# A change to a kernel

A Trainium2 kernel in raw Bass. Each change is traced through the code before it is run; then its result is given, and at the end why.

## The inputs

From the reference program:

~~~python
kernel_name = 'mk_perceiver_d2_seqx_r4_4dc64f'
~~~

The reference program's inputs, by name, type and shape:

~~~text
x: float32 [16, 64, 256]
ctx_1024: float32 [16, 1601, 256]
L0_xattn_Wq: float32 [256, 256]
L0_xattn_bq: float32 [256]
L0_xattn_Wk: float32 [256, 256]
L0_xattn_bk: float32 [256]
L0_xattn_Wv: float32 [256, 256]
L0_xattn_bv: float32 [256]
L0_attn_in_proj_w: float32 [1024, 256]
L0_attn_in_proj_b: float32 [1024]
L0_attn_conv_w: float32 [512, 1, 4]
L0_attn_conv_b: float32 [512]
L0_attn_x_proj_w: float32 [48, 512]
L0_attn_dt_proj_w: float32 [512, 16]
L0_attn_dt_proj_b: float32 [512]
L0_attn_A_log: float32 [512, 16]
L0_attn_D_param: float32 [512]
L0_attn_out_proj_w: float32 [256, 512]
L0_attn_out_proj_b: float32 [256]
L0_ffn_W_fc: float32 [1024, 256]
L0_ffn_W_proj: float32 [256, 1024]
L1_xattn_Wq: float32 [256, 256]
L1_xattn_bq: float32 [256]
L1_xattn_Wk: float32 [256, 256]
L1_xattn_bk: float32 [256]
L1_xattn_Wv: float32 [256, 256]
L1_xattn_bv: float32 [256]
L1_xattn_Wo: float32 [256, 256]
L1_xattn_bo: float32 [256]
L1_attn_Wq: float32 [256, 256]
L1_attn_bq: float32 [256]
L1_attn_Wk: float32 [256, 256]
L1_attn_bk: float32 [256]
L1_attn_Wv: float32 [256, 256]
L1_attn_bv: float32 [256]
L1_attn_Wo: float32 [256, 256]
L1_attn_bo: float32 [256]
L1_attn_Wtq: float32 [2, 256]
L1_attn_btq: float32 [2]
L1_attn_Wfq: float32 [256, 2]
L1_attn_bfq: float32 [256]
L1_ffn_gate_w: float32 [256, 8]
L1_ffn_gate_b: float32 [8]
L1_ffn_w1: float32 [8, 256, 256]
L1_ffn_b1: float32 [8, 256]
L1_ffn_w2: float32 [8, 256, 256]
L1_ffn_b2: float32 [8, 256]
~~~

## The kernel

This version passes the check below. Parts that the changes do not touch are left out, as marked.

~~~python
from contextlib import ExitStack
import numpy as np
import concourse.bass as bass
from concourse import mybir
F32 = mybir.dt.float32
F32R = mybir.dt.float32r
BF16 = mybir.dt.bfloat16
U32 = mybir.dt.uint32
ALU = mybir.AluOpType
ACT = mybir.ActivationFunctionType
AX = mybir.AxisListType
P = 128
B, L, D = 16, 64, 256
LK = 1601
TOK = B * L
TILES = TOK // P
KD = D // P
HALF = 512
# ... lines 19 to 25 left out
CH = DI // P
FF = 1024
FM = FF // P
H, DH = 16, 16
HG = P // DH
# ... lines 31 to 44 left out
    def sb(name, shape, dt=F32):
        return ctx.enter_context(nc.sbuf_tensor(name, shape, dt))
    def ps(name, shape=(P, HALF), dt=F32):
        return ctx.enter_context(nc.psum_tensor(name, list(shape), dt))
    def sem(name):
        return ctx.enter_context(nc.semaphore(name))
# ... lines 51 to 58 left out
        sb, ps, sem = tools(nc, ctx)
# ... lines 60 to 127 left out
def project_in(e, k, n, dst):
    c, h = n % CH, n // CH % 2
    at = (n // (2 * CH) * CH + c) * P
# ... lines 131 to 138 left out
def cross_attention(nc, k, loads):
    scale = 1.0 / float(D) ** 0.5
    with ExitStack() as ctx:
        sb, ps, sem = tools(nc, ctx)
        qT = k.xn[:, :, :].rearrange("p t d -> p (t d)").rearrange("p (c n) -> p c n", c=KD)
# ... lines 144 to 153 left out
        on = sb("on", [P, D])
        onT = sb("onT", [P, KD, P])
        S = ps("S", [P, 4 * HALF])
# ... lines 157 to 163 left out
        s_sc = sem("a_sc")
# ... lines 165 to 173 left out
        s_oe = sem("a_oe")
# ... lines 175 to 189 left out
        bank = [S[:, i * HALF:(i + 1) * HALF] for i in range(4)]
# ... lines 191 to 197 left out
        def _(e):
# ... lines 199 to 201 left out
            for i in range(2, TILES + 1):
                if i < TILES:
                    e.wait_ge(s_sc, i - 1)
# ... lines 205 to 210 left out
        def _(e):
            e.wait_ge(k.s_w0, k.n_w0)
            def project(half):
                for n in range(4 * half, 4 * half + 4):
                    part, m, h = pblocks[n]
                    if n >= 2:
                        e.wait_ge(s_pe, n if n % 4 == 2 else n - 1)
                    w, src = ((k.wq0, k.xT), (k.wk0T, qT))[part]
# ... lines 219 to 236 left out
            def scores(i):
                r = i % 2
                e.wait_ge(s_dT[r], 16 * (i // 2 + 1))
                e.wait_ge(s_ex, i)
                for c, w in enumerate(SC_W):
                    for kt in range(KD):
                        for b in range(2):
                            q = i * P + 64 * b
                            j = e.matmul(S[64 * b:64 * b + 64, c * HALF:c * HALF + w], qkT[:, kt, q:q + 64],
                                         cT[r][:, b, kt, c * HALF:c * HALF + w], start=kt == 0, stop=kt == 1)
                j.then_inc(s_sc, 1)
# ... lines 248 to 265 left out
            def project_out(i):
                e.wait_ge(s_oe, i + 1)
# ... lines 268 to 270 left out
            def turn_normed(n):
                dst = (bank[0], bank[1], tps[0], tps[1])[n]
# ... lines 273 to 319 left out
        def _(e):
            def move(half):
                for n in range(4 * half, 4 * half + 4):
                    part, m, h = pblocks[n]
# ... lines 324 to 340 left out
            def move_normed(n):
                e.wait_ge(s_tn, n + 1)
                src = (bank[0], bank[1], tps[0][:, :], tps[1][:, :])[n]
                e.activation(k.xT[:, :, 2 * n * P:(2 * n + 2) * P].rearrange("p c (u n) -> p c u n", u=2),
                             src.rearrange("p (u c n) -> p c u n", u=2, c=KD), ACT.Copy).then_inc(s_xT, 1)
# ... lines 346 to 348 left out
            for i in range(1, TILES + 2):
                if i >= 2:
# ... lines 351 to 353 left out
                    e.activation(onT[:, :, :], X[:, 0:D].rearrange("p (c n) -> p c n", c=KD), ACT.Copy
                                 ).then_inc(s_oe, 1)
# ... lines 356 to 370 left out
        def _(e):
# ... lines 372 to 374 left out
            def scale_qbk(half):
                at = slice(4 * half, 4 * half + 4)
                e.wait_ge(s_qb, half + 1)
                e.tensor_scalar(qbk[:, at], X[:, at], scale, None, ALU.mult).then_inc(s_q0, 1)
            def evacuate(i, g):
# ... lines 380 to 383 left out
                rows = n_keys(c0)
                e.tensor_copy(pT[0:rows, c0:c0 + n, :],
                              tps[g % 2][0:rows, 0:n * P].rearrange("p (c n) -> p c n", n=P)).then_inc(s_te, 1)
            def maximum(i):
                e.wait_ge(s_sc, i + 1)
                e.reduce_max(mx[:, :], S[:, 0:LK], AX.X).then_inc(s_m1, 1)
# ... lines 390 to 451 left out
def load_states(e, m, g):
    h = UNITS[2 * g // DS][0]
    n = 2 * g % DS
    rows = m.b_dram[h, n:n + 2, :].rearrange("n t -> (n t)")
    e.dma_start(m.bs[g % SLOTS][:, :, :].rearrange("p n t -> p (n t)"),
                rows.unsqueeze(0).to_broadcast([P, 2 * HALF])).then_inc(m.s_bs[g % SLOTS], 16)
def mamba(nc, k, m, loads):
    with ExitStack() as ctx:
        sb, ps, sem = tools(nc, ctx)
        NB = 3
        Q = 2 * P
# ... lines 463 to 467 left out
        S = [k.xn[:, 4:8, :].rearrange("p t d -> p (t d)")] + [k.w_in[:, i, :] for i in range(2)]
# ... lines 469 to 471 left out
        T = ps("T", [P, 2 * HALF])
# ... lines 473 to 486 left out
        s_z = sem("n_z")
# ... lines 488 to 574 left out
        def _(e):
            by_batch = lambda a: a.rearrange("p (b l) -> p b l", l=L)[:, :, 1:L]
# ... lines 577 to 586 left out
            def silu_u(n):
                c, h = n % CH, n // CH
                e.wait_ge(s_cv, 4 * n + 4)
                e.activation(m.u[:, c, h * HALF:(h + 1) * HALF].rearrange("p (b l) -> p b l", l=L),
# ... lines 591 to 632 left out
            for part in (halves[0][:, 0:2, :], halves[0][:, 2:4, :], halves[1]):
                e.activation(part, part, ACT.Ln, bias=1.0).then_inc(s_fa, 1)
# ... lines 635 to 650 left out
            def weigh(s, b):
# ... lines 652 to 654 left out
                for q in (2 * b, 2 * b + 1):
                    if q < 3 or not on_dve(s):
                        i = e.activation(weighed[s % 2][:, q * Q:(q + 1) * Q], T[:, q * Q:(q + 1) * Q], ACT.Copy,
                                         scale=c_of(s, q))
                i.then_inc((s_e0, s_e1)[b], 1)
            def keep_sum(u, b):
# ... lines 661 to 665 left out
                w = slice(0, 2 * Q) if b == 0 else slice(2 * Q, 3 * Q)
                e.activation(ysb[:, w], Y[:, w], ACT.Copy).then_inc(s_yc, 1)
            e.wait_ge(s_z, 2)
# ... lines 669 to 671 left out
            e.activation(CT[:, :, :], T[:, 0:TILES * 2 * DS].rearrange("p (t n) -> p t n", n=2 * DS), ACT.Copy
# ... lines 673 to 688 left out
        def _(e):
            def convolve(n):
                c, r = n % CH, n % 2
                x = xb(k, n).rearrange("p (b l) -> p b l", l=L)
# ... lines 693 to 696 left out
                for j in range(KC):
# ... lines 698 to 700 left out
                    else:
                        e.wait_ge(s_cv, 4 * n + j)
                        e.scalar_tensor_tensor(acc4[r][:, :, j:L], x[:, :, 0:L - j], tap, acc4[r][:, :, j:L],
                                               ALU.mult, ALU.add).then_inc(s_cv, 1)
            def keep_rows(h):
                hs = slice(h * HALF, (h + 1) * HALF)
# ... lines 707 to 714 left out
            def add_parts(c):
                e.wait_ge(s_fa, ac_at["ln", c // 2])
                hs = slice(0, HALF)
# ... lines 718 to 728 left out
            for c in range(CH):
                i = e.tensor_scalar(m.diagD[:, c, :], k.ident[:, :], col(k, "dpar", c), None, ALU.mult)
# ... lines 731 to 734 left out
            e.tensor_tensor(k.x[:, :, :], k.x[:, :, :],
                            rowvec(k, "outb").unsqueeze(1).to_broadcast([P, TILES, D]), ALU.add)
# ... lines 737 to 739 left out
            for r in range(2):
                e.memset(A[r].rearrange("p (b l) -> p b l", l=L)[:, :, 0], 0.0).then_inc(s_z, 1)
# ... lines 742 to 748 left out
            e.wait_ge(s_z, 2)
            def scan(s):
# ... lines 751 to 754 left out
                e.tensor_tensor_scan(S[s % NS], A[s % 2][:, :], dbu[s % NB][:, :, :].rearrange("p c n -> p (c n)"),
                                     0.0, ALU.mult, ALU.add).then_inc(s_h, 1)
            def weigh(s):
# ... lines 758 to 761 left out
                src = T[:, 3 * Q:4 * Q]
                if n == 0:
                    i = e.tensor_scalar(acc[u % 2][:, :], src, c_of(s, 3), None, ALU.mult)
                else:
                    e.wait_ge(s_q, dve_before(s))
                    i = e.scalar_tensor_tensor(acc[u % 2][:, :], src, c_of(s, 3), acc[u % 2][:, :], ALU.mult, ALU.add)
# ... lines 768 to 775 left out
            def gate(u, j):
# ... lines 777 to 780 left out
                dst = k.gated[:, 2 * cp + j, :] if h else g
                e.tensor_tensor(dst, T[:, b * HALF:(b + 1) * HALF], g, ALU.mult).then_inc(s_yg, 1)
# ... lines 783 to 803 left out
        def _(e):
            def open_sum(u, b):
# ... lines 806 to 808 left out
                for q in (2 * b, 2 * b + 1):
                    for j in range(2):
                        c, t = 2 * cp + j, (4 * h + q) * P
                        e.matmul(Y[:, q * Q + j * P:q * Q + (j + 1) * P], m.u[:, c, t:t + P], m.diagD[:, c, :],
                                 start=q == 2 * b and j == 0, stop=False, skip_group_check=True)
            def turn(s, b):
# ... lines 815 to 825 left out
                for q in (2 * b, 2 * b + 1):
                    for j in range(2):
                        i = e.transpose(T[:, q * Q + j * P:q * Q + (j + 1) * P],
                                        S[s % NS][:, j * HALF + q * P:j * HALF + (q + 1) * P], k.ident[:, :])
                i.then_inc(s_t, 1)
            def add(s, b):
# ... lines 832 to 835 left out
                w = slice(2 * b * Q, (3 if b and on_dve(s) else 2 * b + 2) * Q)
                e.matmul(Y[:, w], k.ident[:, :], weighed[s % 2][:, w], start=False, stop=True, skip_group_check=True
                         ).then_inc(s_y, 1)
            def turn_sum(u, j):
# ... lines 840 to 842 left out
                for q in range(4):
                    i = e.transpose(T[:, b * HALF + q * P:b * HALF + (q + 1) * P], ysb[:, q * Q + j * P:q * Q + (j + 1) * P],
                                    k.ident[:, :])
                i.then_inc(s_tt, 1)
            def out_proj(t):
                for c in range(CH):
                    i = e.matmul(out(t, 1), m.sres[:, c, t * P:(t + 1) * P], k.w_out[:, c, :],
                                 start=c == 0 and t % 2 == 0, stop=True, skip_group_check=True)
# ... lines 851 to 894 left out
            for t in range(TILES):
                i = e.transpose(T[:, t * 2 * DS:(t + 1) * 2 * DS], m.bc[32:64, t * P:(t + 1) * P], k.ident[32:64, 32:64])
# ... lines 897 to 915 left out
            e.wait_ge(s_q, dve_before(STEPS))
            for j in range(2):
                turn_sum(len(UNITS) - 1, j)
# ... lines 919 to 924 stand in the diff
    scale = float(DH) ** -0.5
    with ExitStack() as ctx:
        sb, ps, sem = tools(nc, ctx)
# ... lines 928 to 940 left out
        s_fa = sem("f_act")
        s_fv = sem("f_dve")
        mv2 = sb("mv2", [P, TILES, 2])
        veps2 = sb("veps2", [P, TILES])
        sd2 = sb("sd2", [P, TILES])
# ... lines 946 to 955 stand in the diff
        spent = k.gated[:, :, :].rearrange("p c n -> p (c n)")
        nv = 2 * H * DV
        v2 = [spent[:, i * nv:(i + 1) * nv].rearrange("p (h b u d) -> p h b u d", b=2, u=2, d=DV) for i in range(2)]
        ri = sb("hri", [P, H])
        on = sb("hon", [P, D])
# ... lines 961 to 965 left out
        S = [ps(f"hS{i}", [P, 2 * HALF]) for i in range(2)]
        T = [ps(f"hT{i}") for i in range(2)]
        O = ps("hO")
        X = ps("hX")
        s_z = sem("h_z")
        s_pj = sem("h_pj")
        s_b = sem("h_b")
        s_cs = sem("h_cs")
        s_sn = sem("h_sn")
# ... lines 975 to 981 stand in the diff
        s_ex = sem("h_ex")
        s_tp = sem("h_tp")
        s_te = sem("h_te")
# ... lines 985 to 989 left out
        s_oe = sem("h_oe")
# ... lines 991 to 1000 left out
        fp = [S[0][:, i * HALF:(i + 1) * HALF] for i in range(2)]
        yp = [S[1][:, i * HALF:(i + 1) * HALF] for i in range(2)]
        normed = (T[0], X, O, T[1])
# ... lines 1004 to 1006 left out
        pe_steps = [("out", 2), ("t2", 0), ("t2", 1), ("out", 3), *fc(0), ("t2", 2), ("t2", 3), ("cb", 0), ("kp", 0),
                    ("vp", 0), ("pr", 0), ("cb", 1), *fc(1), ("kp", 1), ("vp", 1), ("pr", 1), *fc(2), ("t3", 0), ("pr", 2),
                    *fc(3), ("t3", 1), ("pr", 3), ("kp", 2), ("vp", 2), ("t3", 2), ("kp", 3), ("vp", 3), ("t3", 3)]
        ac_steps = [("r2", 0), ("r2", 1), ("x2", 0), ("x2", 1), ("r2", 2), ("r2", 3), *sq(0), ("x2", 2), ("x2", 3), ("cv", 0),
# ... lines 1011 to 1017 left out
        made = {"pe": 0, "ac": 0, "ve": 0}
# ... lines 1019 to 1032 left out
        def _(e):
# ... lines 1034 to 1037 left out
            ac = lambda *name: e.wait_ge(s_fa, ac_at[name])
            ve = lambda *name: e.wait_ge(s_fv, ve_at[name])
            def out_proj(g):
                bank = normed[g]
                for u in range(2):
                    t = 2 * g + u - HT
                    for c in range(CH):
                        j = e.matmul(bank[:, u * D:(u + 1) * D], k.gated[:, c, t * P:(t + 1) * P], k.w_out[:, c, :],
                                     start=c == 0, stop=c == CH - 1)
                done(j, "out", g)
            def turn_normed2(q):
                ve("xn2", q)
                for u in range(2):
                    for c in range(KD):
                        j = e.transpose(normed[q][:, (2 * u + c) * P:(2 * u + c + 1) * P],
                                        k.xn[:, 2 * q + u, c * P:(c + 1) * P], k.ident[:, :])
                done(j, "t2", q)
            def turn_value_bias():
                ac("x2", 1)
                for c in range(KD):
                    j = e.transpose(X[:, c * P:(c + 1) * P], rowvec(k, "bv4")[:, c * P:(c + 1) * P], k.ident[:, :])
                done(j, "cb", 0)
            def project_value_bias():
                ac("cv", 0)
# ... lines 1062 to 1064 left out
            def first_layer(q):
                tok = slice(q * QT, (q + 1) * QT)
                ac("x2", q)
                for n in range(FM // 2):
                    p = q * (FM // 2) + n
                    if p >= 2:
                        ac("re", p - 2)
# ... lines 1072 to 1077 left out
            def second_layer(q):
                ac("sq", 4 * q + 3)
                if q >= 2:
                    ac("y", q - 2)
# ... lines 1082 to 1086 left out
            def keys_and_values(p):
                if p == 0:
                    ac("x2", 2)
                else:
                    ve("k", p - 1)
                    ac(*(("v", 0), ("x3", 1), ("x3", 2))[p - 1])
                for i, bank, name in ((1, O, "kp"), (2, T[0], "vp")):
# ... lines 1094 to 1099 left out
            def turn_normed3(q):
                ve("xn3", q)
                ac(*(("v", 1), ("x3", 0), ("v", 2), ("v", 3))[q])
                if q == 3:
                    e.wait_ge(s_te, 4)
                for t in (2 * q, 2 * q + 1):
                    for c in range(KD):
                        j = e.transpose(T[0][:, (2 * (t % 2) + c) * P:(2 * (t % 2) + c + 1) * P],
                                        k.xn[:, t, c * P:(c + 1) * P], k.ident[:, :])
                done(j, "t3", q)
            def project(t):
                ac("x3", t // 2)
                if t >= 1:
                    e.wait_ge(s_b, t)
                else:
                    ve("cvec", 0)
                if t >= LEAD + 3:
                    e.wait_ge(s_xa, t - LEAD - 2)
# ... lines 1118 to 1145 stand in the diff
                                 skip_group_check=True)
                j.then_inc(s_sc, 1)
            def turn(t, g):
                e.wait_ge(s_ex, t + 1)
                if 2 * t + g:
                    e.wait_ge(s_te, 2 * t + g)
                if g == 0:
                    ac(*(("v", 3), ("v", 3), ("x3", 3))[min(t, 2)])
                for u in range(4):
                    h = 2 * (4 * g + u)
                    j = e.transpose(T[0][:, u * P:(u + 1) * P], sm[t % 2][:, h:h + 2, :].rearrange("p h n -> p (h n)"),
                                    k.ident[:, :])
                j.then_inc(s_tp, 1)
            def weigh(t):
# ... lines 1160 to 1166 left out
                    for h in range(4 * g, 4 * g + 4):
                        for b in range(2):
                            j = e.matmul(O[64 * b:64 * b + 64, 2 * h * DV:2 * (h + 1) * DV], pT[:, h, 64 * b:64 * b + 64],
                                         v2[t % 2][:, h, b, :, :].rearrange("p u d -> p (u d)"), start=True, stop=True)
# ... lines 1171 to 1177 stand in the diff
                    e.wait_ge(s_xe, min(t - 4, 2))
                for g in range(KD):
                    j = e.transpose(T[1][:, g * P:(g + 1) * P], on[:, g * P:(g + 1) * P], k.ident[:, :])
                j.then_inc(s_ot, 1)
            def project_out(t):
                e.wait_ge(s_oe, t + 1)
                e.wait_ge(s_b, min(t + LEAD + 3, TILES))
# ... lines 1185 to 1189 left out
            def turn_normed(n):
                e.wait_ge(s_xn, 2 * n + 2)
                if n < 3:
                    e.wait_ge(s_oe, min(5 + n, TILES))
                if n >= 1:
                    e.wait_ge(s_xe, n)
                for t in (2 * n, 2 * n + 1):
                    for c in range(KD):
                        j = e.transpose(T[1][:, (2 * (t % 2) + c) * P:(2 * (t % 2) + c + 1) * P],
                                        k.xn[:, t, c * P:(c + 1) * P], k.ident[:, :])
                j.then_inc(s_tx, 1)
            def step(i):
                if tile(i):
                    scores(i)
                if tile(i - 1):
                    turn(i - 1, 0)
                if tile(i + LEAD):
                    project(i + LEAD)
                if tile(i - 2):
                    turn_out(i - 2)
# ... lines 1210 to 1218 stand in the diff
                    turn_normed(i - 6)
            out_proj(2)
            turn_normed2(0)
            turn_normed2(1)
# ... lines 1223 to 1230 left out
            first_layer(1)
            keys_and_values(1)
            second_layer(1)
            first_layer(2)
# ... lines 1235 to 1248 stand in the diff
            step(1)
            step(2)
            turn_normed3(3)
            for i in range(3, TILES + 2):
# ... lines 1253 to 1256 left out
        def _(e):
            done = lambda ins, *name: mark(ins, ac_at, "ac", s_fa, *name)
            pe = lambda *name: e.wait_ge(s_fp, pe_at[name])
            ve = lambda *name: e.wait_ge(s_fv, ve_at[name])
            def root2(q):
                ts = slice(2 * q, 2 * q + 2)
                ve("ep2", q)
                done(e.activation(sd2[:, ts], veps2[:, ts], ACT.Sqrt), "r2", q)
            def move_turned2(q):
                pe("t2", q)
                done(e.activation(k.xT[:, :, 2 * q * P:(2 * q + 2) * P].rearrange("p c (u n) -> p c u n", u=2),
                                  normed[q][:, :].rearrange("p (u c n) -> p c u n", u=2, c=KD), ACT.Copy), "x2", q)
# ... lines 1269 to 1279 left out
            def move_y(q):
                pe("pr", q)
                if q >= 2:
                    e.wait_ge(s_d, OPS * (q - 1))
# ... lines 1284 to 1290 stand in the diff
            def root3(q):
                ts = slice(2 * q, 2 * q + 2)
                ve("ep3", q)
                done(e.activation(sd3[:, ts], veps3[:, ts], ACT.Sqrt), "r3", q)
            def move_normed3(q):
                pe("t3", q)
                done(e.activation(k.xT[:, :, 2 * q * P:(2 * q + 2) * P].rearrange("p c (u n) -> p c u n", u=2),
                                  T[0][:, :].rearrange("p (u c n) -> p c u n", u=2, c=KD), ACT.Copy), "x3", q)
            def spread_values(t):
# ... lines 1300 to 1302 left out
                for u in range(2):
                    rows = slice(64 * u, 64 * u + 64)
                    for b in range(2):
                        src = (k.vx if b == u else k.vs)[rows, t, :, :].rearrange("p (h w) d -> p h w d", w=2)
                        j = e.activation(v2[t % 2][rows, :, b, u, :], src[:, :, u, :], ACT.Copy)
                j.then_inc(s_v2, 1)
            def move_turned(t, g):
# ... lines 1310 to 1312 left out
                e.activation(pT[:, 4 * g:4 * g + 4, :], T[0][:, :].rearrange("p (u n) -> p u n", n=P), ACT.Copy
                             ).then_inc(s_te, 1)
            def move_out(t):
                e.wait_ge(s_ot, t + 1)
# ... lines 1317 to 1331 stand in the diff
            def root(h):
                hs = slice(HT * h, HT * (h + 1))
                e.wait_ge(s_ln, 3 * h + 2)
                e.activation(sd[:, hs], veps[:, hs], ACT.Sqrt).then_inc(s_sd, 1)
            def move_normed(n):
                e.wait_ge(s_tx, n + 1)
                e.activation(k.xT[:, :, 2 * n * P:(2 * n + 2) * P].rearrange("p c (u n) -> p c u n", u=2),
                             T[1][:, :].rearrange("p (u c n) -> p c u n", u=2, c=KD), ACT.Copy).then_inc(s_xe, 1)
            def step(i):
                if tile(i - 1):
                    move_turned(i - 1, 0)
                if tile(i - 2):
                    move_out(i - 2)
# ... lines 1345 to 1351 stand in the diff
                    exponentials(i)
                if i == 5:
                    root(0)
                if i in (6, 7):
# ... lines 1356 to 1366 left out
            done(e.activation(bvT[:, :, :], X[:, 0:D].rearrange("p (c n) -> p c n", c=KD), ACT.Copy), "cv", 0)
# ... lines 1368 to 1370 left out
            move_values(1)
            root3(0)
            move_y(1)
            squares(2)
# ... lines 1375 to 1387 stand in the diff
            step(1)
            root3(3)
            step(2)
# ... lines 1391 to 1393 left out
            root(1)
            move_normed(2)
            move_normed(3)
# ... lines 1397 to 1402 stand in the diff
            hd = DH // 2
            sn = [k.trig[:, 1, i * hd:(i + 1) * hd].unsqueeze(1).to_broadcast([P, 2 * H, hd]) for i in range(2)]
            e.wait_ge(k.s_w4, k.n_w4)
            def sines(t):
                e.wait_ge(s_b, t + 1)
                e.wait_ge(s_fv, ve_at["k", t // 2])
                if t >= 2:
# ... lines 1410 to 1434 stand in the diff
            cs = k.trig[:, 0, :].unsqueeze(1).to_broadcast([P, 2 * H, DH])
            e.wait_ge(k.s_w4, k.n_w4)
            pe = lambda *name: e.wait_ge(s_fp, pe_at[name])
            ac = lambda *name: e.wait_ge(s_fa, ac_at[name])
# ... lines 1439 to 1449 left out
            def deviations2(q):
                ts = slice(2 * q, 2 * q + 2)
# ... lines 1452 to 1458 left out
            def normalise2(q):
                ts = slice(2 * q, 2 * q + 2)
                ac("r2", q)
# ... lines 1462 to 1467 left out
            def spike(q, part):
                n = OPS * q + (6 if part else 0)
# ... lines 1470 to 1476 left out
                if part == 0:
                    ac("y", q)
                for s in ((1, 2), (3, 4))[part]:
# ... lines 1480 to 1487 left out
                if part:
# ... lines 1489 to 1494 left out
            def deviations3(q):
                ts = slice(2 * q, 2 * q + 2)
# ... lines 1497 to 1502 left out
            def normalise3(q):
                ts = slice(2 * q, 2 * q + 2)
                ac("r3", q)
# ... lines 1506 to 1512 left out
                done(e.tensor_tensor(k.x[:, ts, :], k.x[:, ts, :], cvec[:, :].unsqueeze(1).to_broadcast([P, 2, D]), ALU.add),
                     "cx", q)
            def keys(p):
                pe("kp", p)
                done(e.tensor_tensor(k.qkb[:, 2 * p:2 * p + 2, H:2 * H, :], O[:, :].rearrange("p (u h d) -> p u h d", u=2, d=DH),
                                     rowvec(k, "bk4").rearrange("p (h d) -> p h d", d=DH).unsqueeze(1).to_broadcast(
                                         [P, 2, H, DH]), ALU.add), "k", p)
            def queries(t):
                e.wait_ge(s_pj, t + 1)
                e.tensor_tensor(k.qkb[:, t, 0:H, :], X[:, D:2 * D].rearrange("p (h d) -> p h d", d=DH), bias, ALU.add
                                ).then_inc(s_b, 1)
            def cosines(t):
                e.wait_ge(s_b, t + 1)
                own("k", t // 2)
                if t >= 2:
                    e.wait_ge(s_rt, t - 1)
                e.tensor_tensor(t1[t % 2][:, :, :], k.qkb[:, t, :, :], cs, ALU.mult).then_inc(s_cs, 1)
            def rotate(t):
# ... lines 1531 to 1538 stand in the diff
                if t >= 2:
                    e.wait_ge(s_sm, t - 1)
                e.reduce_max(mx[t % 2][:, :], Sv, AX.X).then_inc(s_mx, 1)
                e.wait_ge(s_mx, t + 1)
                if t >= 2:
                    e.wait_ge(s_tp, 2 * (t - 1))
                e.tensor_tensor(sm[t % 2][:, :, :], Sv, mx[t % 2][:, :].unsqueeze(2).to_broadcast([P, H, L]), ALU.subtract
                                ).then_inc(s_sm, 1)
            def divide(t):
                e.wait_ge(s_pv, t + 1)
                Ov = O[:, 0:H * DV].rearrange("p (h d) -> p h d", d=DV)
                e.reciprocal(ri[:, :], Ov[:, :, DH]).then_inc(s_ri, 1)
# ... lines 1551 to 1553 left out
                e.tensor_tensor(on[:, :].rearrange("p (h d) -> p h d", d=DH), Ov[:, :, 0:DH],
                                ri[:, :].unsqueeze(2).to_broadcast([P, H, DH]), ALU.mult).then_inc(s_on, 1)
# ... lines 1556 to 1562 left out
            def normalise(h):
                hs = slice(HT * h, HT * (h + 1))
# ... lines 1565 to 1576 left out
            def step(i):
# ... lines 1578 to 1581 left out
                if tile(i + LEAD):
                    queries(i + LEAD)
                    cosines(i + LEAD)
# ... lines 1585 to 1640 left out
def phase_and_experts(nc, k, out):
    scale = 1.0 / float(D) ** 0.5
    n_pairs = float(L * L)
    with ExitStack() as ctx:
        sb, ps, sem = tools(nc, ctx)
        qT = k.w_in
        kT = sb("k5T", [P, KD, TOK])
# ... lines 1648 to 1653 left out
        diag, dd = (cn[:, HT * i:HT * (i + 1), :].rearrange("p t d -> p (t d)").rearrange(
            "p (g t n) -> p g t n", g=2, n=L) for i in range(2))
        dq = pT[:, :, :].rearrange("p t n -> p (t n)").rearrange("p (g t n) -> p g t n", g=2, n=L)
        dist = k.rows[:, 4:6, :].rearrange("p r d -> p (r d)").rearrange("p (t n) -> p t n", n=L)
        dev = k.xz[:, 0, :].rearrange("p (t n) -> p t n", n=L)
# ... lines 1659 to 1661 left out
        ok = sb("ok", [P, TILES, L])
        ady = sb("ady", [P, TILES, L])
        sm = k.xz[:, 1, :].rearrange("p (t n) -> p t n", n=L)
        pb = k.w_out[:, :, :].rearrange("p c (t n) -> p (c t) n", n=P)
        cnT = qT
# ... lines 1667 to 1669 left out
        reT = k.rows[0:2, 0:4, :].rearrange("p r d -> p (r d)")
# ... lines 1671 to 1681 left out
        combT = kT[0:E, 0, :]
        hid = [a[:, :, :].rearrange("p t n -> p (t n)") for a in (ok, ady)]
        BK = [ps(f"BK{i}") for i in range(8)]
# ... lines 1685 to 1688 left out
        s_z = sem("p_z")
# ... lines 1690 to 1712 left out
        pe_steps = ([("v", t) for t in range(TILES)] + [("qk", 0), ("qk", 1), "row"] + [("qk", n) for n in range(2, 6)]
                    + ["sum", ("qk", 6), ("qk", 7), "sumsq", "reT", "scores", ("pT", 0), ("pv", 0), ("pv", 1), ("pT", 1),
# ... lines 1715 to 1726 left out
        made = {"pe": 0, "ac": 0, "ve": 0}
# ... lines 1728 to 1749 left out
        def _(e):
            done = lambda ins, name: mark(ins, pe_at, "pe", s_pe, name)
            ac = lambda name: e.wait_ge(s_ac, ac_at[name])
            ve = lambda name: e.wait_ge(s_ve, ve_at[name])
            e.wait_ge(k.s_w5, k.n_w5)
            for t in range(TILES):
                if t >= 4:
                    ac(("v", t - 4))
# ... lines 1758 to 1761 left out
            def project(n):
                w, m, h = n // 4, n // 2 % 2, n % 2
                ac(("v", 4 + n) if n < 4 else ("qk", n - 4))
# ... lines 1765 to 1783 left out
            ac(("qk", 5))
            ve("re")
            for t in range(TILES):
                i = e.transpose(BK[t // 4][0:2, (t % 4) * P:(t % 4 + 1) * P], re[:, t, :], k.ident[:, :])
            done(i, "reT")
            ac(("qk", 7))
            for t in range(TILES):
                for c in range(KD):
                    for b in range(2):
                        q = slice(t * P + 64 * b, t * P + 64 * b + 64)
                        i = e.matmul(BK[7][64 * b:64 * b + 64, t * L:(t + 1) * L], qT[:, c, q], kT[:, c, q],
                                     start=c == 0, stop=c == 1)
            done(i, "scores")
            def turn(h):
                ac(("exp", h))
                for u, t in enumerate(tiles_of(h)):
                    i = e.transpose(BK[4 + h][:, u * P:(u + 1) * P], pb[:, t, :], k.ident[:, :])
                done(i, ("pT", h))
            def weigh(g):
                if g == 0:
                    ve(("pT", 0))
                    ac("reT")
                elif g == 2:
                    ac(("pT", 1))
# ... lines 1808 to 1811 left out
            def turn_context(g):
                ve(("cn", g))
                if g >= 2:
                    ac(("cT", g - 2))
                for u in range(2):
                    for c in range(KD):
                        i = e.transpose(BK[6 + g % 2][:, (2 * u + c) * P:(2 * u + c + 1) * P],
                                        cn[:, 2 * g + u, c * P:(c + 1) * P], k.ident[:, :])
                done(i, ("cT", g))
            def project_out(g):
                ac(("cT", g))
# ... lines 1823 to 1830 left out
            def turn_normed(h):
                for u, t in enumerate(tiles_of(h)):
                    e.wait_ge(s_xn, t + 1)
                    if u < 2:
                        ac(("cT", 3))
                    else:
                        e.wait_ge(s_xh, t - 1)
                    for c in range(KD):
                        i = e.transpose(BK[6 + u % 2][:, c * P:(c + 1) * P], k.xn[:, t, c * P:(c + 1) * P], k.ident[:, :])
# ... lines 1840 to 1851 left out
            def product(dst, hi, lo, w_hi, w_lo, first, last):
                for i, (a, b) in enumerate(((hi, w_hi), (hi, w_lo), (lo, w_hi))):
                    ins = e.matmul(dst, a, b, start=first and i == 0, stop=last and i == 2)
# ... lines 1855 to 1876 left out
            def first_shares(h):
                e.wait_ge(s_t, NT * (h + 1))
                ve(("x", 3))
                for u, t in enumerate(tiles_of(h)):
                    i = e.transpose(BK[4 + h][0:E, u * P:(u + 1) * P], comb[:, t, :], k.ident[:, :])
# ... lines 1882 to 1934 left out
        def _(e):
# ... lines 1936 to 1938 left out
            def large(j):
                e.wait_ge(k.s_w[j % SLOTS_W], 16 * (j // SLOTS_W + 1))
                e.activation(k.w_hi[j // 2][:, j % 2, :, :], k.raw[j % SLOTS_W][:, :, :], ACT.Copy).then_inc(s_hi, 1)
# ... lines 1942 to 1967 left out
            e.wait_ge(s_z, 1)
            for h in range(2):
                ve(("sub", h))
                for b in range(2):
                    rows = slice(64 * b, 64 * b + 64)
# ... lines 1973 to 1975 left out
            def move_context(g):
                pe(("cT", g))
                src = BK[6 + g % 2][:, :].rearrange("p (u c n) -> p c u n", u=2, c=KD)
                dst = cnT[:, :, 2 * g * P:(2 * g + 2) * P].rearrange("p c (u n) -> p c u n", u=2)
                done(e.activation(dst, src, ACT.Copy), ("cT", g))
            def move_normed(h):
                for u, t in enumerate(tiles_of(h)):
                    e.wait_ge(s_tp, t + 1)
                    src = BK[6 + u % 2][:, 0:D].rearrange("p (c n) -> p c n", c=KD)
                    e.activation(k.x_hi[:, :, t * P:(t + 1) * P], src, ACT.Copy)
                    e.activation(k.xT[:, :, t * P:(t + 1) * P], src, ACT.Copy).then_inc(s_xh, 1)
# ... lines 1987 to 2000 left out
            def shares_across(h):
                e.wait_ge(s_cp, h + 1)
                e.activation(combT[:, h * HALF:(h + 1) * HALF], BK[4 + h][0:E, :], ACT.Copy).then_inc(s_ct, 1)
# ... lines 2004 to 2027 left out
        def _(e):
            e.memset(pb[:, :, :], 0.0).then_inc(s_z, 1)
# ... lines 2030 to 2034 left out
        def _(e):
            pe = lambda name: e.wait_ge(s_pe, pe_at[name])
            ac = lambda name: e.wait_ge(s_ac, ac_at[name])
# ... lines 2038 to 2095 left out
            chain(e.tensor_scalar(ok[:, :, :], ok[:, :, :], -NEG, NEG, ALU.mult, ALU.add), "add")
# ... lines 2097 to 2104 left out
            def denominators(h):
                ac(("exp", h))
                ts = slice(HT * h, HT * (h + 1))
                for b in range(2):
                    rows = slice(64 * b, 64 * b + 64)
# ... lines 2110 to 2227 left out
def perceiver(nc, t, out):
    with ExitStack() as ctx:
        sb, ps, sem = tools(nc, ctx)
# ... lines 2231 to 2235 left out
        k.ident = sb("ident", [P, P])
        k.cols = sb("cols", [P, NCOLS])
        k.rows = sb("rows", [P, NROWS, D])
        k.b_dram = nc.dram_tensor("b_rows", (2, DS, HALF), F32, kind="Internal").ap()
        k.trig = sb("trig", [P, 2, DH])
        k.own_head = sb("own_head", [P, HG])
# ... lines 2242 to 2271 left out
        k.w_out = sb("w_out", [P, CH, D])
# ... lines 2273 to 2285 left out
        def early_loads(e):
# ... lines 2287 to 2292 left out
            e.dma_start(k.w_out[:, :, :], t["w_out"].rearrange("(c p) n -> p c n", p=P)).then_inc(k.s_w2, 16)
# ... lines 2294 to 2296 left out
            e.dma_start(k.btq[:, :], t["btq"].unsqueeze(0).to_broadcast([P, 2])).then_inc(k.s_w5, 16)
            e.dma_start(k.wg[:, :, :], t["wg"].rearrange("(c p) n -> p c n", p=P)).then_inc(k.s_w6, 16)
            e.dma_start(k.gateb[:, :], t["gateb"].unsqueeze(0).to_broadcast([P, E])).then_inc(k.s_w6, 16)
# ... lines 2300 to 2357 left out
        def late_weights(e):
# ... lines 2359 to 2365 left out
            for c in range(KD):
                e.dma_start(k.c0T[:, c, :].rearrange("p (b n) -> p b n", n=L),
                            t["ctxT"][:, c * P:(c + 1) * P, 0:L].rearrange("b p n -> p b n")).then_inc(k.s_w4, 16)
# ... lines 2369 to 2404 left out
def layout(inputs):
    a = {n: np.asarray(v) for n, v in inputs.items()}
    T = np.transpose
# ... lines 2408 to 2415 left out
    rows = [a[n] for n in ("L0_xattn_bv", "L0_attn_out_proj_b", "L1_xattn_bq", "L1_xattn_bk", "L1_xattn_bv",
# ... lines 2417 to 2443 left out
~~~

## The check

Each version is built for the chip and then run in the instruction-level simulator with its race detector on. The run must end, and the outputs must be finite and agree with the reference within bounds. A version can fail by a data race, a semaphore race, a deadlock, NaN or inf, wrong values, a read of memory that it has not written, or a refusal by the build. The simulator fills memory that was never written with NaN and refuses most reads of bytes that still belong to an earlier tile.

## Change 1, to the kernel above

~~~diff
--- before.py
+++ after.py
@@ -919,6 +919,8 @@
 QUARTERS = 4
 QT = 2 * P
 OPS = 14
+SPAN = 32
+HC = H * SPAN // P
 LEAD = 3
 def ffn_and_heads(nc, k):
     beta, thr, spikes = 0.9, 1.0, 5
@@ -946,10 +948,9 @@
         rstd2 = sb("rstd2", [P, TILES])
         by_head = lambda a: a.rearrange("p (h d) -> p h d", d=DH)
         t1, t2 = ([by_head(k.w_in[:, j, i * HALF:(i + 1) * HALF]) for i in range(2)] for j in range(2))
-        rot = [by_head(k.w_out[:, 2 * i:2 * i + 2, :].rearrange("p c d -> p (c d)")) for i in range(2)]
-        qT = [sb(f"q4T{i}", [P, KD, P]) for i in range(4)]
-        kT = [sb(f"k4T{i}", [P, KD, P]) for i in range(2)]
-        kb = [sb(f"hkb{i}", [P, 2, KD, HG * L]) for i in range(2)]
+        rot = [sb(f"hrot{i}", [P, 2 * H, SPAN]) for i in range(2)]
+        qT = [sb(f"q4T{i}", [P, HC, P]) for i in range(4)]
+        kT = [sb(f"k4T{i}", [P, HC, P]) for i in range(4)]
         mx = [sb(f"hmx{i}", [P, H]) for i in range(2)]
         sm = [sb(f"hsm{i}", [P, H, L]) for i in range(2)]
         pT = sb("hpT", [P, H // 2, P])
@@ -975,7 +976,7 @@
         s_rt = sem("h_rt")
         s_tq = sem("h_tq")
         s_qe = sem("h_qe")
-        s_kb = sem("h_kb")
+        s_ke = sem("h_ke")
         s_sc = sem("h_sc")
         s_mx = sem("h_mx")
         s_sm = sem("h_sm")
@@ -1118,28 +1119,37 @@
                 for c in range(KD):
                     j = e.matmul(X[:, D:2 * D], k.xT[:, c, t * P:(t + 1) * P], k.w4[0][:, c, :], start=c == 0, stop=c == 1)
                 j.then_inc(s_pj, 1)
-            def turn_rotated(t):
-                e.wait_ge(s_rt, t + 1)
-                if t >= 1:
-                    e.wait_ge(s_qe, t)
+            def turn_rotated(t, part):
+                if part == 0:
+                    e.wait_ge(s_rt, t + 1)
+                    if t >= 1:
+                        e.wait_ge(s_ke, t)
+                    else:
+                        ac("x2", 3)
+                    if t - 4 >= 0:
+                        e.wait_ge(s_oe, t - 3)
                 else:
-                    ac("x2", 3)
-                if t - 4 >= 0:
-                    e.wait_ge(s_oe, t - 3)
-                for c in range(2 * KD):
-                    j = e.transpose(T[1][:, c * P:(c + 1) * P], rot[t % 2][:, c * HG:(c + 1) * HG, :].rearrange("p h d -> p (h d)"),
-                                    k.ident[:, :])
+                    e.wait_ge(s_qe, t + 1)
+                for c in range(HC):
+                    at = part * H + c * P // SPAN
+                    j = e.transpose(T[1][:, c * P:(c + 1) * P],
+                                    rot[t % 2][:, at:at + P // SPAN, :].rearrange("p h d -> p (h d)"), k.ident[:, :])
                 j.then_inc(s_tq, 1)
             def scores(t):
-                e.wait_ge(s_kb, t + 1)
+                e.wait_ge(s_ke, t + 1)
                 if t == 0:
                     ac("y", 3)
                 if t >= 2:
                     e.wait_ge(s_sm, t - 1)
-                for g in range(KD):
-                    for b in range(2):
-                        e.matmul(S[t % 2][64 * b:64 * b + 64, g * HALF:(g + 1) * HALF], qT[t % 4][:, g, 64 * b:64 * b + 64],
-                                 kb[t % 2][:, b, g, :], start=True, stop=False, skip_group_check=True)
+                for c in range(HC // 2):
+                    for j in range(P // SPAN):
+                        for g in range(2):
+                            c2, rows = c + g * HC // 2, slice(j * SPAN, j * SPAN + DH)
+                            h = c2 * P // SPAN + j
+                            for b in range(2):
+                                e.matmul(S[t % 2][64 * b:64 * b + 64, h * L:(h + 1) * L], qT[t % 4][rows, c2, 64 * b:64 * b + 64],
+                                         kT[t % 4][rows, c2, 64 * b:64 * b + 64], start=True, stop=False,
+                                         skip_group_check=True)
                 for g in range(KD):
                     j = e.matmul(S[t % 2][:, g * HALF:(g + 1) * HALF], k.ident16[:, :],
                                  k.masked16[:, :].unsqueeze(1).to_broadcast([P, HG, L]), start=False, stop=True,
@@ -1171,7 +1181,7 @@
                 j.then_inc(s_pv, 1)
             def turn_out(t):
                 e.wait_ge(s_on, t + 1)
-                e.wait_ge(s_qe, min(t + 4, TILES))
+                e.wait_ge(s_ke, min(t + 4, TILES))
                 if t >= 1:
                     e.wait_ge(s_oe, t)
                 if t >= 5:
@@ -1210,9 +1220,11 @@
                 if tile(i - 1):
                     turn(i - 1, 1)
                 if tile(i + 2):
-                    turn_rotated(i + 2)
+                    turn_rotated(i + 2, 0)
                 if tile(i - 1):
                     weigh(i - 1)
+                if tile(i + 2):
+                    turn_rotated(i + 2, 1)
                 if tile(i - 2):
                     project_out(i - 2)
                 if i in (6, 7):
@@ -1235,14 +1247,16 @@
             turn_normed3(0)
             project(0)
             second_layer(2)
+            turn_rotated(0, 0)
             project(1)
-            turn_rotated(0)
+            turn_rotated(0, 1)
             first_layer(3)
             turn_normed3(1)
             project(2)
             second_layer(3)
-            turn_rotated(1)
+            turn_rotated(1, 0)
             keys_and_values(2)
+            turn_rotated(1, 1)
             turn_normed3(2)
             step(0)
             keys_and_values(3)
@@ -1284,7 +1298,7 @@
                 done(e.activation(y[q % 2][:, :], yp[q % 2], ACT.Copy), "y", q)
             def move_values(p):
                 if p == 0:
-                    e.wait_ge(s_z, 3)
+                    e.wait_ge(s_z, 5)
                 pe("vp", p)
                 done(e.activation(k.vx[:, 2 * p:2 * p + 2, :, 0:DH], T[0][:, :].rearrange("p (u h d) -> p u h d", u=2, d=DH),
                                   ACT.Copy), "v", p)
@@ -1317,15 +1331,13 @@
                 if t:
                     e.wait_ge(s_wo, t)
                 e.activation(onT[:, :, :], T[1][:, 0:D].rearrange("p (c n) -> p c n", c=KD), ACT.Copy).then_inc(s_oe, 1)
-            def move_rotated(t):
-                e.wait_ge(s_tq, t + 1)
-                src = T[1][:, :].rearrange("p (c n) -> p c n", n=P)
+            def move_rotated(t, part):
+                e.wait_ge(s_tq, 2 * t + part + 1)
                 if t >= 4:
                     e.wait_ge(s_sc, t - 3)
-                e.activation(qT[t % 4][:, :, :], src[:, 0:KD, :], ACT.Copy)
-                if t >= 2:
-                    e.wait_ge(s_kb, t - 1)
-                e.activation(kT[t % 2][:, :, :], src[:, KD:2 * KD, :], ACT.Copy).then_inc(s_qe, 1)
+                dst = (qT, kT)[part][t % 4]
+                e.activation(dst[:, :, :], T[1][:, :].rearrange("p (c n) -> p c n", n=P), ACT.Copy
+                             ).then_inc((s_qe, s_ke)[part], 1)
             def exponentials(t):
                 e.wait_ge(s_sm, t + 1)
                 e.activation(sm[t % 2][:, :, :], sm[t % 2][:, :, :], ACT.Exp, scale=scale).then_inc(s_ex, 1)
@@ -1345,7 +1357,8 @@
                 if tile(i - 1):
                     move_turned(i - 1, 1)
                 if tile(i + 2):
-                    move_rotated(i + 2)
+                    move_rotated(i + 2, 0)
+                    move_rotated(i + 2, 1)
                 if tile(i):
                     spread_values(i)
                 if tile(i):
@@ -1375,13 +1388,15 @@
             move_normed3(0)
             root3(1)
             move_y(2)
-            move_rotated(0)
+            move_rotated(0, 0)
+            move_rotated(0, 1)
             squares(3)
             move_normed3(1)
             root3(2)
             move_y(3)
-            move_rotated(1)
+            move_rotated(1, 0)
             move_values(2)
+            move_rotated(1, 1)
             move_normed3(2)
             step(0)
             move_values(3)
@@ -1397,6 +1412,8 @@
         @block.gpsimd
         def _(e):
             e.memset(k.vx[:, :, :, DH:DV], 1.0).then_inc(s_z, 1)
+            for r in range(2):
+                e.memset(rot[r][:, :, DH:SPAN], 0.0).then_inc(s_z, 1)
             e.wait_ge(s_fp, pe_at["out", 3])
             for r in range(2):
                 e.memset(v2[r][:, :, :, :, :], 0.0).then_inc(s_z, 1)
@@ -1410,25 +1427,8 @@
                     e.wait_ge(s_rt, t - 1)
                 e.tensor_tensor(t2[t % 2][:, :, 0:hd], k.qkb[:, t, :, hd:DH], sn[0], ALU.mult)
                 e.tensor_tensor(t2[t % 2][:, :, hd:DH], k.qkb[:, t, :, 0:hd], sn[1], ALU.mult).then_inc(s_sn, 1)
-            def spread_keys(t):
-                e.wait_ge(s_qe, t + 1)
-                if t >= 2:
-                    e.wait_ge(s_sc, t - 1)
-                for c in range(KD):
-                    for b in range(2):
-                        j = e.tensor_tensor(kb[t % 2][:, b, c, :].rearrange("p (h n) -> p h n", n=L),
-                                            kT[t % 2][:, c, b * L:(b + 1) * L].unsqueeze(1).to_broadcast([P, HG, L]),
-                                            k.own_head[:, :].unsqueeze(2).to_broadcast([P, HG, L]), ALU.mult)
-                j.then_inc(s_kb, 1)
-            sines(0)
-            spread_keys(0)
-            sines(1)
-            sines(2)
-            for i in range(TILES):
-                if tile(i + 1):
-                    spread_keys(i + 1)
-                if tile(i + LEAD):
-                    sines(i + LEAD)
+            for t in range(TILES):
+                sines(t)
         @block.vector
         def _(e):
             bias = rowvec(k, "bq4").rearrange("p (h d) -> p h d", d=DH)
@@ -1531,8 +1531,8 @@
                 e.wait_ge(s_cs, t + 1)
                 e.wait_ge(s_sn, t + 1)
                 if t >= 2:
-                    e.wait_ge(s_tq, t - 1)
-                e.tensor_tensor(rot[t % 2][:, :, :], t1[t % 2][:, :, :], t2[t % 2][:, :, :], ALU.add).then_inc(s_rt, 1)
+                    e.wait_ge(s_tq, 2 * (t - 1))
+                e.tensor_tensor(rot[t % 2][:, :, 0:DH], t1[t % 2][:, :, :], t2[t % 2][:, :, :], ALU.add).then_inc(s_rt, 1)
             def shift(t):
                 e.wait_ge(s_sc, t + 1)
                 Sv = S[t % 2][:, :].rearrange("p (h n) -> p h n", n=L)
~~~

### Trace

**Step 1. Inventory of the hunks.**
- Constants: `SPAN = 32`, `HC = H * SPAN // P` = 4.
- Buffers: `rot` leaves `k.w_out` for own tensors [128, 32, 32]. `qT` becomes four of [128, 4, 128], `kT` goes from two to four of the same shape, and `kb` is removed.
- Semaphores: `s_kb` is replaced by `s_ke`.
- PE: `turn_rotated(t, part)` uses bank T[1] and `s_tq` twice per tile. `scores` issues small matmuls per head into S[t%2].
- PE `turn_out` waits on `s_ke`, and the step and prologue orders change.
- ACT: `move_values` waits for `s_z` 5. `move_rotated(t, part)` increments `s_qe` or `s_ke`, with new step and prologue positions.
- Pool: two memsets of rot columns 16:32, no `spread_keys`, and a plain loop of `sines`.
- DVE: `rotate` waits for `s_tq` 2(t-1) and writes columns 0:16.

**Step 2. Space and shapes.** Per partition, rot adds 2 × 4096 bytes, qT adds 4 × 1024, and kT goes from 2 × 1024 to 4 × 2048. That is 8192 + 4096 + 6144 = 18432 bytes more. `kb` frees 2 × 2 × 2 × 512 × 4 = 16384. Net growth is 2048 bytes, and the full total cannot be formed.

**Step 3. Padding of rot: who writes columns 16:32?** `e.memset(rot[r][:, :, DH:SPAN], 0.0)` on Pool does, for both slots. `rotate` writes only 0:DH, so the zeros stay. `s_z` counts 1 (vx) + 2 (rot) + 2 (v2) = 5, and `move_values(0)` waits for 5.

PE runs `keys_and_values(1)`, which waits `ac("v", 0)`, before `turn_rotated(0, 0)`. The first transpose is therefore ordered after the memsets by that chain.

**Step 4. Indices of the transposes.** Part 0, c=0: at = 0, heads 0:4, 4 × 32 = 128 columns. c=3: at = 12, heads 12:16. Part 1, c=3: at = 28, rows 28:32 of 32. Each output is 128 columns and four fill T[1] exactly. Head h of the queries lands in chunk h//4 at partitions 32(h%4) to +16, and the keys do likewise. Start partitions 0, 32, 64 and 96 are legal row tiles.

**Step 5. Reuse of T[1], rot, qT and kT.** For t=0, part 0 waits `ac("x2", 3)`. Part 1 waits `s_qe` ≥ 1, so the query copy has ended. For t=1, part 0 waits `s_ke` ≥ 1. For t=5, it also waits `s_oe` ≥ 2, after `move_out(1)`.

ACT `move_rotated(t, part)` waits `s_tq` ≥ 2t+part+1, which is 1, 2, 3, 4 in order. For t=4 it waits `s_sc` ≥ 1, so tile 0's scores have read slot 0. `rotate(2)` waits `s_tq` ≥ 2, and both parts of tile 0 have then read rot[0]. `rotate(7)` waits 12, covering tile 5. These counts agree.

Does `scores` miss the query copy? It waits only `s_ke` ≥ t+1, but PE itself waited `s_qe` ≥ t+1 in part 1. That wait closes it.

**Step 6. Could the new order hang?** In step i, PE issues turn(i-1, 1), turn_rotated(i+2, 0), weigh(i-1), turn_rotated(i+2, 1). ACT issues move_turned(i-1, 1), then both moves, then spread_values(i). `weigh(i-1)` needs the values spread in the previous step, so ACT's second move is reachable.

`turn_out(i-2)` waits `s_ke` ≥ i+2, which is tile i+1, turned in step i-1. For i=2 it waits 4, and tile 3 was turned in step 1. At the end the bound is min(t+4, 8) = 8, also reachable.

In the prologue, `turn_rotated(0, 0)` now precedes `project(1)`. This needs DVE to run rotate(0) before queries(1), and that DVE order is in left-out lines. `turn_rotated(1, 0)`, `keys_and_values(2)`, `turn_rotated(1, 1)` matches ACT's move_rotated, move_values(2), move_rotated. No cycle appears in the printed lines.

**Step 7. Pool loop.** `sines(t)` waits `s_b`, the key step and, for t ≥ 2, `s_rt` ≥ t-1. These counts come from DVE and do not depend on the removed `spread_keys`. The printed waits on `s_kb` leave together with their increments.

**Step 8. Loop of scores by hand, t=0.** HC//2 = 2, P//SPAN = 4.
- c=0, j=0, g=0: c2=0, h=0, columns 0:64, bank 0 of S[0]; b=0 writes partitions 0:64 and b=1 writes 64:128.
- g=1: c2=2, h=8, columns 512:576, bank 1.
- j=1: h=1 in bank 0, h=9 in bank 1.
- Last trip, c=1, j=3: h=7 at 448:512 in bank 0, then h=15 at 960:1024 in bank 1.

All 16 heads get their columns, with `start=True, stop=False` on every one.

**Step 9. What becomes of the written bits?** The mask follows: `j = e.matmul(S[t % 2][:, g * HALF:(g + 1) * HALF], k.ident16[:, :]`, with `start=False`. It must add onto all 512 columns.

By the Trainium skill's PSUM page, a matmul with the first flag clears the written bits of the whole 2 KiB bank across the 32-partition quadrants it writes, then sets only its own columns. A later matmul without the flag adds where the bit is set and overwrites elsewhere.

In bank 0, quadrants 0 and 1, h=0 sets columns 0:64. h=1 clears them and sets 64:128, and so on to h=7. Before the mask only columns 448:512 have the bit. The same holds for b=1 in quadrants 2 and 3, and in bank 1 only h=15 keeps it.

The mask matmul therefore overwrites heads 0 to 6 and 8 to 14 with the mask alone. In the old code one 512-column product per bank and half set every bit, so this loss is new. `skip_group_check=True` also switches off the group check here.

**Step 10. What follows from that?** `reduce_max` and the subtraction see only the mask for 14 of 16 heads. The exponentials are then equal over the unmasked keys, so each of those heads gives a plain mean of the values. Nothing is NaN or unwritten, because the mask write covers every column. This happens for all eight tiles on every schedule, and the result feeds `project_out` and the later phases.

**Step 11. Row tiles sharing a bank.** Row tile 0 writes bank 0, then bank 1, then row tile 1 writes bank 0 again, quadrants 0 and 1. The Trainium skill's PSUM page warns that TensorE writes from different row tiles into one bank and quadrant can collide. Two bank-1 matmuls stand between them, but no wait orders them. On the chip this is a real hazard. Whether the race detector models it between two PE instructions in one queue cannot be read from the code.

**Step 12. Weighing.** The certain fault is step 9: repeated bank clears before a `start=False` mask. It gives finite, wrong attention in 14 heads. The row-tile collision is possible and would count as a race if the detector reports it. The prologue order on DVE is unseen. The remaining doubt for a pass is only that the bounds might absorb the loss of those scores. Wrong values is the forecast.

Verdict before the run: it gives wrong values (chance of passing: 6 in 100).

### Result

The version failed with a data race.

~~~text
PsumBankConflict: PSUM bank conflict (core 0): PE WRITE(hS0) and the earlier PE WRITE(hS0) both use PSUM bank 0, partitions 0-31, and nothing orders them: the earlier instruction is PE instruction #1535 and engine PE is only synchronized with PE instructions through #1526. PSUM collision: two Tensor Engine matmuls from different row tiles (stationary operands at SBUF partitions 0 and 32, tiling mode 32x64) write the same PSUM bank quadrant (partitions 0-63 and 0-63) without ordering. The PE array runs different row tiles of one tiling mode concurrently; on trn2 this is NRT error 1004 (PSUM_COLLISION) at 4 or more fp32 columns per matmul and silently wrong sums at 1-2 columns.
Prior Instruction I-4552 :  PE Matmult wait:S[f_act]>=52 out=[dt.float32@hS0_set:[[1024, 64], [1, 64]]] in=[dt.float32@k4T0_set:[[512, 16], [1, 64]], dt.float32@q4T0_set:[[512, 16], [1, 64]]] start_tensor_calc=True stop_tensor_calc=False tile_size=(32, 64) tile_position=(0, 0) 
Current Instruction I-4556 :  PE Matmult out=[dt.float32@hS0_set+64:[[1024, 64], [1, 64]]] in=[dt.float32@k4T0_set+16384:[[512, 16], [1, 64]], dt.float32@q4T0_set+16384:[[512, 16], [1, 64]]] start_tensor_calc=True stop_tensor_calc=False tile_size=(32, 64) tile_position=(32, 0) 
Prior Instruction Traceback:
  File
~~~

## Trying a fix

Step 11 named the message's fault: PE's I-4552 and I-4556 write bank 0 of `hS0` from row tiles (0, 0) and (32, 0), and PE is synchronized only through #1526, short of #1535. Step 9's bit clearing stands behind it. One repair is a completion wait at each row-tile change, and one `start=True` per bank and half.

~~~diff
--- before.py
+++ after.py
@@ -978,4 +978,5 @@
         s_qe = sem("h_qe")
         s_ke = sem("h_ke")
+        s_rw = sem("h_rw")
         s_sc = sem("h_sc")
         s_mx = sem("h_mx")
@@ -1142,13 +1143,18 @@
                 if t >= 2:
                     e.wait_ge(s_sm, t - 1)
-                for c in range(HC // 2):
-                    for j in range(P // SPAN):
+                for j in range(P // SPAN):
+                    if j:
+                        e.wait_ge(s_rw, (P // SPAN - 1) * t + j)
+                    for c in range(HC // 2):
                         for g in range(2):
                             c2, rows = c + g * HC // 2, slice(j * SPAN, j * SPAN + DH)
                             h = c2 * P // SPAN + j
                             for b in range(2):
-                                e.matmul(S[t % 2][64 * b:64 * b + 64, h * L:(h + 1) * L], qT[t % 4][rows, c2, 64 * b:64 * b + 64],
-                                         kT[t % 4][rows, c2, 64 * b:64 * b + 64], start=True, stop=False,
-                                         skip_group_check=True)
+                                i = e.matmul(S[t % 2][64 * b:64 * b + 64, h * L:(h + 1) * L],
+                                             qT[t % 4][rows, c2, 64 * b:64 * b + 64],
+                                             kT[t % 4][rows, c2, 64 * b:64 * b + 64], start=j == 0 and c == 0,
+                                             stop=False, skip_group_check=True)
+                    if j < P // SPAN - 1:
+                        i.then_inc(s_rw, 1)
                 for g in range(KD):
                     j = e.matmul(S[t % 2][:, g * HALF:(g + 1) * HALF], k.ident16[:, :],
~~~

Each row tile now issues its eight products together, and the next waits for the last of them: counts 3t+1 to 3t+3, with three increments per tile. The first product of each bank and half clears the bits; the rest set their own columns, so the mask adds everywhere. Reuse of a slot is ordered through `s_sm`. Risks are one more semaphore, the switch to the mask's full-array mode, and unseen DVE order. A pass is likely. Chance of passing: 85 in 100.

The patched version passed the check.

The run confirms that a wait at each row-tile change removes the reported conflict, and the values agree. The patched version was not run on a chip. The patch cures the fault and keeps the compact per-head layout. It gives up every overlap between row tiles: each change waits for the previous tile's last product, on both banks. The regrouping, the waits and the new start flags were not tested apart.

## Why change 1 failed

The deciding rule is in the message and in the Trainium skill's PSUM page, and the two agree: writes from different row tiles of one tiling mode into one bank and quadrant need ordering, which queue order does not supply. Before the change each score product took all 128 rows of `qT` and of the masked `kb`, so the row tile never changed. By that page a chip would be harmed too: these matmuls are 64 columns wide, and it gives error 1004 from 4 columns up.

The written bits had the same protection: one 512-column product per bank and half set every bit that the `start=False` mask relied on.

The trace in hindsight. Step 11 reached the pair but left it open, and step 12 called it "possible" and ranked it below the wrong values.

The assumption was that a collision between two instructions in one PE queue might not count. Yet the step itself cited the page's warning, and the printed loop has no wait inside it. The result reports this PSUM bank conflict as a data race. Such a conflict is met while the scores are being written, before any output is compared, so it came first.

The second fault, in step 9, follows from the skill's written-bit rule, though no run shows it alone: the conflict came first. The patched version does not have it: `start=j == 0 and c == 0` clears each bank once per half, before its other heads are written.

To carry over. When matmuls are split by partition slices of the operands, list the row tile, bank and quadrant of each. Any two different row tiles of one tiling mode that write one bank and quadrant need a semaphore wait or an explicit drain between them, even in one PE queue.
